# A change to a kernel

A Trainium2 kernel in raw Bass. Each change is traced through the code before it is run; then its result is given, and at the end why.

## The inputs

From the reference program:

~~~python
kernel_name = 'mk_gnn_preln_d1_gnn_r8_5a9f36'
_drawn_inputs = setup_inputs
def setup_inputs(seed: int=0):
    np.random.seed(seed)
    _w = jnp.asarray
    def _rec_inputs():
        import jax
        import jax.numpy as jnp
        _gk = jax.random.key(seed)
        x = -0.000202 + 1 * jax.random.normal(jax.random.fold_in(_gk, 1), (6250, 64), jnp.float32)
        src = jax.random.randint(jax.random.fold_in(_gk, 2), (200000,), 0, 6250, jnp.int32)
        dst = jax.random.randint(jax.random.fold_in(_gk, 3), (200000,), 0, 6250, jnp.int32)
        _o = jnp.argsort(dst, stable=True)
        src = src[_o]
        dst = dst[_o]
        return (x, src, dst)
    x, src, dst = _rec_inputs()
    def _L0_gnn_setup():
        import jax, jax.numpy as jnp
        import numpy as np
        N_NODES = 12500
        N_EDGES = 200000
        D = 64
        def _ngcf_conv(x, W1, W2, src, dst, n_nodes):
            ones = jnp.ones(src.shape[0], dtype=x.dtype)
            deg_out = jnp.clip(jax.ops.segment_sum(ones, src, num_segments=n_nodes), 1.0)
            deg_in = jnp.clip(jax.ops.segment_sum(ones, dst, num_segments=n_nodes), 1.0)
            norm = jax.lax.rsqrt(deg_out[src] * deg_in[dst])
            h_src = x[src]
            h_dst = x[dst]
            msg = (h_src @ W1 + h_src * h_dst @ W2) * norm[:, None]
            agg = jax.ops.segment_sum(msg, dst, num_segments=n_nodes)
            return x @ W1 + agg
        key = jax.random.key(seed)
        ks = jax.random.split(key, 8)
        s = 1.0 / np.sqrt(D)
        return {'x': jax.random.normal(ks[0], (N_NODES, D), dtype=jnp.float32), 'edge_src': jax.random.randint(ks[1], (N_EDGES,), 0, N_NODES, dtype=jnp.int32), 'edge_dst': jax.random.randint(ks[2], (N_EDGES,), 0, N_NODES, dtype=jnp.int32), 'W1_1': jax.random.normal(ks[3], (D, D), dtype=jnp.float32) * s, 'W2_1': jax.random.normal(ks[4], (D, D), dtype=jnp.float32) * s, 'W1_2': jax.random.normal(ks[5], (D, D), dtype=jnp.float32) * s, 'W2_2': jax.random.normal(ks[6], (D, D), dtype=jnp.float32) * s}
    _L0_gnn_all = _L0_gnn_setup()
    _L0_gnn_in = {k: v for k, v in _L0_gnn_all.items() if k in ('W1_1', 'W2_1', 'W1_2', 'W2_2')}
    del _L0_gnn_all
    return {'x': x, 'src': src, 'dst': dst, 'L0_gnn_W1_1': _L0_gnn_in['W1_1'], 'L0_gnn_W2_1': _L0_gnn_in['W2_1'], 'L0_gnn_W1_2': _L0_gnn_in['W1_2'], 'L0_gnn_W2_2': _L0_gnn_in['W2_2']}
def setup_inputs(seed=0):
    import zlib
    import numpy as np
    out = dict(_drawn_inputs(seed))
    spreads = {}
    factors = {}
    for name, (base, spread) in spreads.items():
        noise = np.random.default_rng([zlib.crc32(name.encode()), seed]).standard_normal(out[name].shape)
        drawn = base * np.exp(spread * noise) if base else spread * noise
        out[name] = jnp.asarray(drawn.astype(out[name].dtype))
    for name, factor in factors.items():
        out[name] = (out[name] * factor).astype(out[name].dtype)
    return out
~~~

## The kernel

This version passes the check below. Parts that the changes do not touch are left out, as marked.

~~~python
from contextlib import ExitStack
import numpy as np
import concourse.bass as bass
from concourse import mybir
ACT = mybir.ActivationFunctionType
ALU = mybir.AluOpType
AX = mybir.AxisListType
BF16 = mybir.dt.bfloat16
FP16 = mybir.dt.float16
FP8 = mybir.dt.float8e4
FP8E5 = mybir.dt.float8e5
F32 = mybir.dt.float32
I16 = mybir.dt.int16
I32 = mybir.dt.int32
U8 = mybir.dt.uint8
N, E, F = 6250, 200000, 64
T = 49
NP = T * 128
HC = 1584
D = 3
CH = T + 1
W = 2088
GW = 168
GD = GW * D
NG = 13
WG = 17
WP = WG * 128
# ... lines 28 to 30 left out
SLOTS, XS = 128, 144
CHUNK = 500
CHUNKS = E // CHUNK
EP = 205056
FAR = 1 << 20
KM = 8192
# ... lines 37 to 39 left out
NB = 3
UW = 24
BW = 8
UB = UW // BW
RES = NG - 1 - NB
EPS = 1e-05
MADE = list(range(NB, NG)) + list(range(NB))
UNITS = [(g, k) for g in MADE for k in range((GW if g < NG - 1 else W - GW * (NG - 1)) // UW)]
# ... lines 48 to 55 stand in the diff
    return T if g == NG - 1 else GD * (g + 1) // 128
def host_arrays(x, src, dst, w11, w21, w12, w22):
    x = np.asarray(x)
    src, dst = np.asarray(src), np.asarray(dst)
    sd = np.zeros((EP, 2), np.int32)
    sd[:, 0], sd[:, 1] = np.arange(EP) % 128, FAR
    sd[:E, 0], sd[:E, 1] = src, dst
    dl = np.full((CHUNKS + 6, CHUNK), FAR, np.int32)
    dl.reshape(-1)[:E] = dst
    sh = np.full((128, HC), 1 << 14, np.int32)
# ... lines 66 to 70 left out
    ws = [np.concatenate([np.asarray(a), np.asarray(b)], 0) for a, b in ((w11, w21), (w12, w22))]
    return {
        "sd": sd, "dl": dl, "lasts": np.ascontiguousarray(dl[:CHUNKS, CHUNK - 1].reshape(1, CHUNKS)), "srch": sh,
        "xr": np.ascontiguousarray(xr.reshape(T, 128, F).transpose(1, 0, 2)).reshape(128, T * F),
        "xt": xt, "w": np.ascontiguousarray(np.concatenate(ws, 1)), "cst": constants(),
    }
C_ID, C_Q = 0, 128
C_X = C_Q + WG
C_G = C_X + 1
C_END = C_G + NG
# ... lines 81 to 87 stand in the diff
class Count:
    def __init__(self, sem):
        self.sem, self.n = sem, 0
    def up(self, instruction):
        instruction.then_inc(self.sem, 1)
        self.n += 1
        return self.n
SEQ = list(range(RES, NG - 1)) + list(range(RES)) + [NG - 1]
ORDER = [(1, g) for g in range(NG)] + [(2, g) for g in SEQ]
AT = {x: i for i, x in enumerate(ORDER)}
KNOWN = tiles_done(NG - 4)
ROWS = ((0, 25), (25, CH))
ND, NX = 4, 6
# ... lines 101 to 106 left out
def features_at(layer, t):
    pieces = FIRST_PIECES if layer == 1 else SEGMENTS
    return 1 + next(i for i, (a, b) in enumerate(pieces) if a <= t < b) + (NF1 if layer == 2 else 0)
def row_tiles(g):
    return (0 if g == 0 else tiles_done(g - 1)), tiles_done(g)
def out_n(g):
    return min(group_windows(g) * D, N - g * GD)
def stores_before(g):
    return 0 if g == NG - 1 else sum(h < NG - 1 and h % NB == g % NB for h in MADE[:MADE.index(g)])
JOBS = [(0,)] + [(u, u + 1) for u in range(1, NU - 1, 2)]
# ... lines 117 to 159 stand in the diff
PIECE = 4 * UW
def build(nc, sd, dl, lasts, srch, xr, xt, w, cst, out):
    ctx = ExitStack()
    def sb(name, shape, dt):
        return ctx.enter_context(nc.sbuf_tensor(name, shape, dt))
    def sem(name):
        return ctx.enter_context(nc.semaphore(name))
    def scratch(name, shape, dt):
# ... lines 168 to 181 stand in the diff
    C = sb("C", [128, C_END], F32)
    wt = sb("wt", [128, 2 * F], F32)
    il = sb("il", [128, 128], BF16)
    i8 = sb("i8", [128, 3 * R8], BF16)
# ... lines 186 to 188 left out
    powers = sb("powers", [128, 2 * R8], I16)
# ... lines 190 to 193 left out
    LAST = group_windows(NG - 1)
    S = sb("S", [128, 4 * NP + 4 * CH * LAST], FP8)
    hT = S[:, 0:4 * NP].bitcast(F32)
    AL = S[:, 4 * NP:4 * NP + 4 * CH * LAST]
# ... lines 198 to 209 left out
    v_lo = take_oh(VB * 2 * UW * R8, BF16, 2).rearrange("p (j x) -> p j x", j=VB)
    a_t = take_oh(2 * WP, BF16, 2)
    hi_t = take_oh(WP, BF16, 2)
    p1_q, p2_q, val_q = (take_oh(128 * KEPT, BF16, 2) for _ in range(3))
    oh_at[0] = 0
    gqs = {i: take_oh(T * 2 * F, FP16, 2).rearrange("p (t f) -> p t f", f=2 * F) for i in (1, 2)}
    dinv = take_oh(ND * GD, F32, 4).rearrange("p (b d) -> p b d", b=ND)
    Yt, Ut = (take_oh(2 * GD, F32, 4).rearrange("p (b d) -> p b d", b=2) for _ in range(2))
    xo = OH[:, 0:NX * 4 * GD].bitcast(F32).rearrange("p (b d) -> p b d", b=NX)
    g2_bytes = OH[:, T * 4 * F:2 * T * 4 * F]
# ... lines 220 to 226 stand in the diff
    xi = sb("xi", [128, 6], I32)
    sd8 = sb("sd8", [128, 2], I32)
    io = sb("io", [128, GD], FP16)
    ring = sb("ring", [128, RING, UB * CH], F32)
    xoh = sb("xoh", [128, 2, GD], FP16)
# ... lines 232 to 235 left out
    def cols(n):
        used[0] += n
        assert used[0] <= SM
        return sm[:, used[0] - n:used[0]]
    tmp = cols(128)
    hist = cols(T).bitcast(I32)
    digit = [cols(T).bitcast(I32) for _ in range(2)]
    deg, deg_o = cols(T), cols(T)
    below = [cols(WG) for _ in range(2)]
    negative_q, near_q, both = cols(WG), cols(WG), cols(WG)
    word, word_i, total_w = cols(WG), cols(WG).bitcast(I32), cols(WG)
    deg_d = cols(D * WG).bitcast(I32)
    deg_i = cols(D * WG)
    r_i, r_o, r_n = cols(D * WG), cols(T), cols(T)
# ... lines 250 to 256 stand in the diff
    inv, gm, s2 = cols(1), cols(1), cols(1)
    checks, looked = cols(NG), cols(GW).bitcast(U8)
    worst, total = cols(1), cols(3)
    PS = ctx.enter_context(nc.psum_tensor("PS", [128, 8 * 512], F32))
# ... lines 261 to 273 left out
    g_sd = lay(2 * TP * 2 * XS, I32, 4)
# ... lines 275 to 277 left out
    PT3 = TP * 128
    rel, wq = (lay(3 * XS, BF16, 2) for _ in range(2))
    marks = [xoh[:, j, :].bitcast(BF16) for j in range(2)]
    valid = marks[1]
# ... lines 282 to 288 stand in the diff
    rows_flat = rows[:, :, :].rearrange("p t f -> p (t f)")
    xsq = AB[:, 2 * AW:2 * AW + 4 * T * F].bitcast(F32).rearrange("p (t f) -> p t f", f=F)
    rf, ri = row[:, :], row[:, :].bitcast(I32)
    g_sd3 = g_sd.rearrange("p (w n) -> p w n", w=2 * TP)
    gs = g_sd.rearrange("p (w n c) -> p w n c", n=XS, c=2)
    gs_16 = g_sd.bitcast(I16).rearrange("p (w n c) -> p w n c", n=XS, c=4)[:, :, 0:128, 0]
    s_last, s_cst, s_idf, s_w, s_x = (sem(f"s_{x}") for x in ("last", "cst", "idf", "w", "x"))
    s_dst, s_dv = sem("s_dst"), sem("s_dv")
    s_key = [sem(f"s_key{i}") for i in range(5)]
    s_gt = [sem(f"s_gt{i}") for i in range(3)]
    s_dinv = [sem(f"s_dinv{i}") for i in range(ND)]
    s_xt = [sem(f"s_xt{i}") for i in range(NX)]
    s_aw = [sem(f"s_aw{i}") for i in range(NB)]
    s_ar = [[sem(f"s_ar{i}{h}") for h in range(2)] for i in range(NB)]
    s_out = [sem(f"s_out{i}") for i in range(NX)]
    g_cst, g_xg = sem("g_cst"), sem("g_xg")
    g_row = [[sem(f"g_row{i}{j}") for j in range(NPART)] for i in range(2)]
    g_x8 = [sem(f"g_x8{i}") for i in range(2)]
    v_own, v_oh, v_tab, v_part, v_neg, v_diag = (sem(f"v_{x}") for x in ("own", "oh", "tab", "part", "neg", "diag"))
    v_idx = [sem(f"v_idx{i}") for i in range(2)]
    v_sub, v_var, v_rn, v_norm, v_idb = (sem(f"v_{x}") for x in ("sub", "var", "rn", "norm", "idb"))
    v_key, v_top, v_w8, v_e8, v_off, v_x8 = (sem(f"v_{x}") for x in ("key", "top", "w8", "e8", "off", "x8"))
    v_degi, v_dinv, v_dego, v_dro = (sem(f"v_{x}") for x in ("degi", "dinv", "dego", "dro"))
# ... lines 312 to 314 left out
    a_in, a_part, a_chunk, a_below, a_v = (sem(f"a_{x}") for x in ("in", "part", "chunk", "below", "v"))
    a_sq, a_root, a_tr, a_h0, a_h, a_a, a_gq = (sem(f"a_{x}") for x in ("sq", "root", "tr", "h0", "h", "a", "gq"))
    a_y, a_e, a_g = (sem(f"a_{x}") for x in ("y", "e", "g"))
    p_tr, p_v, p_h0, p_a, p_h, p_l = (sem(f"p_{x}") for x in ("tr", "v", "h0", "a", "h", "l"))
# ... lines 319 to 342 left out
    def by_window(x):
        return x.rearrange("p (w j) -> p w j", j=D)
    def proj(i):
        return bank(3 + i % 2)
    def sync(e):
        def load_roots(i):
            layer, g = ORDER[i]
            n, b = group_windows(g) * D, i % ND
            if i == 0:
                e.wait_ge(s_dv, 16)
# ... lines 353 to 359 stand in the diff
                e.wait_ge(s_gt[0], 16)
                e.wait_ge(p_half, 2 * NG)
            if k >= NX:
                e.wait_ge(s_out[b], 16 * (k // NX))
            mo = out_n(g)
            e.dma_start(xo[0:F, b, 0:mo], xt[:, g * GD:g * GD + mo]).then_inc(s_xt[b], 16)
# ... lines 366 to 369 left out
        def spill(g):
            e.wait_ge(a_a, LAST_OF[g] + 1)
            e.dma_start(a_dram[g], a_buf(g).bitcast(I32)).then_inc(s_aw[g % NB], 16)
        def reload(i, half):
            layer, g = ORDER[i + NB]
            e.wait_ge(p_half, 2 * i + half + 1)
            if layer == 1:
                if half:
                    e.wait_ge(v_chk, i + 1)
                else:
                    e.wait_ge(s_aw[g % NB], 64)
            c_ = slice(GW * ROWS[half][0], GW * ROWS[half][1])
            e.dma_start(a_buf(g).bitcast(I32)[:, c_], a_dram[g][:, c_]).then_inc(s_ar[g % NB][half], 16)
        def store(g):
            k, mo = SEQ.index(g), out_n(g)
            e.wait_ge(v_o, k + 1)
            e.dma_start(out[:, g * GD:g * GD + mo], xo[0:F, k % NX, 0:mo]).then_inc(s_out[k % NX], 16)
        e.dma_start(l_i, lasts.to_broadcast([128, CHUNKS])).then_inc(s_last, 16)
        e.dma_start(C[:, C_Q:C_END], cst[:, C_Q:C_END]).then_inc(s_cst, 16)
        e.dma_start(rows_flat, xr).then_inc(s_x, 16)
        e.dma_start(C[:, 0:C_Q], cst[:, 0:C_Q]).then_inc(s_idf, 16)
        e.dma_start(wt[:, :], w).then_inc(s_w, 16)
        for g in MADE[0:4]:
            spill(g)
        e.wait_ge(v_idx[1], NPART)
        e.dma_start(first_dram.rearrange("(w q) a -> q (w a)", w=WG), i1[:, 1, :],
                    allow_slow_non_contiguous=True).then_inc(s_key[1], 16)
# ... lines 397 to 403 stand in the diff
        e.wait_ge(v_dinv, 1)
        e.dma_start(dinv_dram.rearrange("a (w q j) -> (a q) w j", w=WG, j=D),
                    r_i.rearrange("p (w j) -> p w j", j=D)).then_inc(s_dv, 16)
        e.wait_ge(v_top, 1)
        e.dma_start(top_dram.rearrange("a b -> b a"), top[0:1, :]).then_inc(s_key[3], 16)
        e.wait_ge(s_key[3], 16)
        e.dma_start(key8, bass.AP(tensor=top_dram.tensor, offset=top_dram.offset,
                                  ap=[[1, 8], [0, 128 // 8], [1, 1]])).then_inc(s_key[4], 16)
# ... lines 412 to 419 left out
        e.wait_ge(p_a, NU)
# ... lines 421 to 448 left out
    def gpsimd(e):
# ... lines 450 to 460 left out
        e.iota(io[:, :].rearrange("p (j w) -> p j w", j=D), [[1, D], [D, GW]], base=0, channel_multiplier=0, allow_small_or_imprecise_dtypes=True).then_inc(g_cst, 1)
        def gather(k, p):
            table, to = ((dl, chunks), (sd, g_sd3))[k]
            e.wait_ge(v_idx[k], p + 1)
            if p >= 2:
                if k:
                    e.wait_ge(a_in, p - 1)
                else:
                    e.wait_ge(v_idx[1], p - 1)
            w0, w1 = PARTS[p]
            for j in range(w0, w1):
                e.indirect_dma_start(to[:, slot(p, j), :], None, table,
                                     bass.IndirectOffsetOnAxis(ap=i1[:, k, j:j + 1], axis=0)).then_inc(g_row[k][p], 16)
# ... lines 474 to 481 stand in the diff
        gather(1, 3)
        gather(0, 5)
        gather(1, 4)
        gather(1, 5)
        e.wait_ge(v_w8, 1)
        e.wait_ge(s_key[1], 16)
        e.indirect_dma_start(at8, None, first_dram, bass.IndirectOffsetOnAxis(ap=w8, axis=0)).then_inc(g_x8[0], 16)
# ... lines 489 to 497 left out
    def vector(e):
        own = Count(v_own)
        def then(instruction):
            e.wait_ge(v_own, own.up(instruction))
        def rsqrt(r, v, n, roots, last):
# ... lines 503 to 508 left out
            e.scalar_tensor_tensor(r, u, 1.5, r, ALU.add, ALU.mult).then_inc(last, 1)
            e.wait_ge(last, 1)
        def first_chunks():
            for j in range(*PARTS[0]):
                counted = own.up(e.tensor_scalar(marks[j - PARTS[0][0]][:, 0:CHUNKS], l_i, q3[:, j:j + 1], None, ALU.is_lt, ALU.add,
                                                 accum_out=below[0][:, j:j + 1]))
            e.wait_ge(v_own, counted)
            w_ = slice(*PARTS[0])
            e.tensor_copy(i1[:, 0, w_], below[0][:, w_]).then_inc(v_idx[0], 1)
        def first_edges():
            w0, w1 = PARTS[0]
            w_ = slice(w0, w1)
            e.wait_ge(g_row[0][0], 16 * (w1 - w0))
# ... lines 522 to 525 left out
            e.scalar_tensor_tensor(i1[:, 1, w_], below[0][:, w_], float(CHUNK), below[1][:, w_], ALU.mult, ALU.add).then_inc(v_idx[1], 1)
        def next_chunks(p):
            w_ = slice(*PARTS[p])
            e.wait_ge(a_chunk, p)
            e.tensor_scalar(i1[:, 0, w_], below[0][:, w_], -0.5, 0.5 * CHUNKS, ALU.mult, ALU.add).then_inc(v_idx[0], 1)
        def next_edges(p):
            w_ = slice(*PARTS[p])
            e.wait_ge(a_below, p)
            then(e.scalar_tensor_tensor(both[:, w_], below[0][:, w_], float(CHUNK), below[1][:, w_], ALU.mult, ALU.add))
            e.tensor_scalar(i1[:, 1, w_], both[:, w_], -0.5, 0.5 * CHUNK * (CHUNKS + 1), ALU.mult, ALU.add).then_inc(v_idx[1], 1)
        def key_views(p):
            w0, w1 = PARTS[p]
            n = w1 - w0
            return [x[:, 0:n * XS] for x in (rel, valid, wq)] + [s16[:, 0:n * 128], val_q[:, places(p)]]
        def split_slots(p):
            n = PARTS[p][1] - PARTS[p][0]
            rel_, valid_, wq_, s_, val_ = key_views(p)
            e.wait_ge(a_in, p + 1)
            if p:
                e.wait_ge(a_part, 3 * p)
            if p >= 3:
                e.wait_ge(p_v, jobs_until(p - 3))
            own.up(e.tensor_scalar(part16[:, 0, 0:n * 128], s_, 4, 7, ALU.logical_shift_right, ALU.bitwise_and))
            own.up(e.tensor_scalar(part16[:, 1, 0:n * 128], s_, 7, None, ALU.logical_shift_right))
            e.tensor_scalar(part16[:, 2, 0:n * 128], s_, 1, 7, ALU.logical_shift_right, ALU.bitwise_and).then_inc(v_part, 1)
            known = own.up(e.tensor_scalar(valid_, rel_, float(D), None, ALU.is_lt))
            odd = own.up(e.tensor_scalar(val_.bitcast(I16), s_, 1, None, ALU.bitwise_and))
            return known, odd
# ... lines 554 to 560 stand in the diff
            bits = own.up(e.tensor_scalar(wq_.bitcast(I16), rel_, 1024.0, 16256.0 - 896.0, ALU.mult, ALU.add))
            e.wait_ge(v_own, shift)
            e.tensor_tensor(val_.rearrange("p (w n) -> p w n", n=128), rel_.rearrange("p (w n) -> p w n", n=XS)[:, :, 0:128],
                            val_.rearrange("p (w n) -> p w n", n=128), ALU.mult).then_inc(v_tab, 1)
            return bits
        def count_slots(p, bits):
# ... lines 567 to 574 stand in the diff
            then(e.tensor_scalar(mean[:, t0:t1], mean[:, t0:t1], 1.0 / F, None, ALU.mult))
        def norm_subtract(k):
            t0, t1 = HALVES[k]
            e.tensor_tensor(xc[:, t0:t1, :], xc[:, t0:t1, :], per_node(mean[:, t0:t1], t1 - t0), ALU.subtract).then_inc(v_sub, 1)
        def norm_variance(k):
            t0, t1 = HALVES[k]
            e.wait_ge(a_sq, k + 1)
            then(e.tensor_reduce(var[:, t0:t1], xsq[:, t0:t1, :], AX.X, ALU.add))
        def norm_scale(k):
            t0, t1 = HALVES[k]
# ... lines 585 to 604 stand in the diff
                            .to_broadcast([128, UW // 2, T, 2]), ALU.is_equal).then_inc(v_oh, 1)
        def low_one_hots(u, first):
            n0 = (UNITS[u][1] - first) * UW
            job = job_of(u)
            v0 = JOBS[job].index(u) * UW * R8
            e.wait_ge(a_v, job + 1)
            e.tensor_tensor(oh_lo[:, u % OB, :].rearrange("p (w a b c) -> p w a b c", a=R8, b=R8 // 2, c=2),
                            u_lo[:, n0 * R8 * 2:(n0 + UW) * R8 * 2].rearrange("p (w a c) -> p w a c", a=R8, c=2).unsqueeze(3)
                            .to_broadcast([128, UW, R8, R8 // 2, 2]),
                            v_lo[:, job % VB, v0:v0 + UW * R8].rearrange("p (w b c) -> p w b c", b=R8 // 2, c=2).unsqueeze(2)
                            .to_broadcast([128, UW, R8, R8 // 2, 2]), ALU.mult).then_inc(v_oh, 1)
        def digits_of(words, n, to):
            own.up(e.tensor_scalar(to[0], words, 255, None, ALU.bitwise_and))
            own.up(e.tensor_scalar(to[1], words, 8, 255, ALU.logical_shift_right, ALU.bitwise_and))
            then(e.tensor_scalar(to[2], words, 16, None, ALU.logical_shift_right))
        def degrees_in():
            d3 = deg_d.rearrange("p (w j) -> p w j", j=D)
            e.wait_ge(v_own, own.n)
            then(e.tensor_copy(word_i, word))
            digits_of(word_i, WG, [d3[:, :, j] for j in range(D)])
            then(e.tensor_tensor(total_w, d3[:, :, 0], d3[:, :, 1], ALU.add))
            e.tensor_scalar(deg_i, deg_d, 1.0, None, ALU.max).then_inc(v_degi, 1)
# ... lines 627 to 639 stand in the diff
            high = own.up(e.tensor_scalar(hi8i, sd8[:, 0:1], 7, None, ALU.logical_shift_right))
            then(e.tensor_tensor(rel8, sd8[:, 1:2], q8, ALU.subtract))
            then(e.tensor_scalar(late, rel8, float(D), float(FAR), ALU.is_ge, ALU.mult))
            own.up(e.tensor_copy(lo8, lo8i))
            own.up(e.tensor_copy(hi8, hi8i))
            own.up(e.tensor_scalar(ok8, rel8, float(D), None, ALU.is_lt))
            then(e.tensor_tensor(dst8, sd8[:, 1:2], late, ALU.add))
            e.tensor_tensor(off8, dst8.to_broadcast([128, NG]), C[:, C_G:C_G + NG], ALU.subtract).then_inc(v_off, 1)
            e.tensor_scalar(x_lo, il[:, :], lo8, None, ALU.is_equal).then_inc(v_x8, 1)
            e.tensor_scalar(x_hi, il[:, 0:T], hi8, ok8, ALU.is_equal, ALU.mult).then_inc(v_x8, 1)
        def spread_tables():
            e.tensor_scalar(idb[:, :], il[:, :], ip[:, :], None, ALU.is_equal).then_inc(v_idb, 1)
            e.memset(minus_big[:, :], -BIG).then_inc(v_diag, 1)
            for k, to in enumerate((diag_1, diag_2)):
                e.scalar_tensor_tensor(to[:, :].rearrange("p (w k) -> p w k", k=R8),
                                       il[:, :].unsqueeze(2).to_broadcast([128, 128, R8]), ip[:, :],
                                       powers[:, k * R8:(k + 1) * R8].bitcast(BF16).unsqueeze(1).to_broadcast([128, 128, R8]),
                                       ALU.is_equal, ALU.mult).then_inc(v_diag, 1)
        e.wait_ge(g_cst, 7)
        for b in range(OB):
            ones = own.up(e.memset(hi_unit(b)[:, :, T, :], 1.0))
        spread_tables()
        e.wait_ge(s_last, 16)
# ... lines 663 to 669 stand in the diff
        first_edges()
        norm_mean(1)
        next_chunks(2)
        next_chunks(3)
        norm_subtract(0)
# ... lines 675 to 678 left out
        count_slots(0, bits)
        factors = first = 0
        for u in range(NU):
            g, k = UNITS[u]
# ... lines 683 to 722 stand in the diff
                if k == k0:
                    factors, first = low_factors(g, k0, k1), k0
            e.wait_ge(v_own, max(factors, ones))
            low_one_hots(u, first)
        def degrees_out():
            e.wait_ge(p_h, NU + 1)
            with nc.allow_low_precision(reason="sums of whole numbers below 2^24"):
                then(e.tensor_reduce(hist, bank(7)[:, 0:UB * CH].rearrange("p (b s) -> p s b", b=UB)[:, 0:T, :], AX.X, ALU.add))
            own.up(e.tensor_scalar(digit[0], hist, 8, None, ALU.logical_shift_right))
# ... lines 732 to 758 left out
        def check_entries(g):
            n = 4 * group_windows(g)
            if NB <= g < NG - 1:
                e.wait_ge(s_ar[g % NB][1], 16 * (g // NB))
# ... lines 763 to 766 left out
            e.tensor_scalar(looked[:, 0:n], a_buf(g)[:, T * n:(T + 1) * n].bitcast(U8), 1.0, None, ALU.mult, ALU.max,
                            accum_out=checks[:, g:g + 1]).then_inc(v_chk, 1)
        def scale(i):
# ... lines 770 to 775 left out
            e.wait_ge(s_dinv[i % ND], 16 * (i // ND + 1))
            e.wait_ge(v_t, i + 1)
            e.tensor_tensor(T_[0:F], T_[0:F], dinv[0:F, i % ND, 0:n], ALU.mult).then_inc(v_m, 1)
# ... lines 779 to 787 left out
        def sorted_check():
            e.wait_ge(s_dst, 16)
            e.scalar_tensor_tensor(not_sorted[:, 0:1563], dst_i[:, 0:1563], 1.0, dst_i[:, 1:1564], ALU.mult, ALU.is_gt,
                                   accum_out=bad[:, 0:1]).then_inc(v_sort, 1)
        def largest_row():
            e.memset(row[:, 4:132], 1.0).then_inc(v_two, 1)
            e.wait_ge(a_g, KNOWN)
            e.tensor_reduce(gm, row_sums[:, 0:KNOWN], AX.X, ALU.max).then_inc(v_gm, 1)
# ... lines 796 to 838 left out
        e.wait_ge(p_a, NU)
# ... lines 840 to 876 left out
    def scalar(e):
# ... lines 878 to 883 left out
        def chunk_signs(p):
            w0, w1 = PARTS[p]
# ... lines 886 to 889 left out
            for j in range(w0, w1):
                made = e.activation(signs[:, j - w0, 0:CHUNKS], l_i, ACT.Sign, bias=near_q[:, j:j + 1], accum_out=below[0][:, j:j + 1])
            made.then_inc(a_chunk, 1)
        def edge_signs(p, step=None):
            w0, w1 = PARTS[p]
# ... lines 895 to 900 left out
            if p == 3 and not step:
                e.wait_ge(a_chunk, 5)
            if not step:
                e.wait_ge(g_row[0][p], 16 * (w1 - w0))
            for j in range(w0, w1) if step is None else [w0 + step]:
# ... lines 906 to 932 stand in the diff
                e.activation(to[:, places(p)].bitcast(I16), part16[:, 2, 0:n], ACT.Copy,
                             scale=128.0 * (k + 1), bias=128.0 * 127).then_inc(a_part, 1)
        def table_copies(p):
            w0, w1 = PARTS[p]
            n = (w1 - w0) * 128
            from_ = bank(6).bitcast(BF16)
            e.wait_ge(p_tr, p + 1)
            e.activation(hi_t[:, w0 * 128:w1 * 128], from_[:, 512:512 + n], ACT.Copy).then_inc(a_tr, 1)
            e.activation(a_t[:, 2 * w0 * 128:2 * w1 * 128].rearrange("p (w c) -> p w c", c=2),
                         from_[:, 0:n].unsqueeze(2).to_broadcast([128, n, 2]), ACT.Copy).then_inc(a_tr, 1)
        def spread(job):
# ... lines 944 to 946 left out
            e.wait_ge(p_v, job + 1)
            if job >= VB:
                e.wait_ge(v_oh, 2 * (JOBS[job - VB][-1] + 1))
            e.activation(v_lo[:, job % VB, 0:n], bank(6)[:, 0:n], ACT.Relu, bias=minus_big[:, :]).then_inc(a_v, 1)
        def h0_copy(job):
            t0 = 4 * job
            n = min(4, T - t0)
            e.wait_ge(p_h0, job + 1)
            e.activation(hT[0:F, t0 * 128:(t0 + n) * 128], bank(H0_BANK.get(job, 6))[0:F, 0:n * 128], ACT.Copy).then_inc(a_h0, 1)
        def evict(u):
# ... lines 957 to 962 left out
            if k == 0 and stores_before(g):
                e.wait_ge(s_aw[g % NB], 16 * stores_before(g))
            e.activation(a_words(g)[:, :, k * UW:(k + 1) * UW].rearrange("p s (b w) -> p b s w", b=UB),
                         sums(u)[:, :, 0:BW, :].rearrange("p b x s -> p b s x"), ACT.Copy, scale=BYTE).then_inc(a_a, 1)
        e.wait_ge(s_last, 16)
        e.wait_ge(v_neg, 1)
        for p in range(1, 5):
            chunk_signs(p)
        edge_signs(1)
# ... lines 972 to 987 stand in the diff
                spread(JOB_AT.index(u))
            if u in (8, 9):
# ... lines 990 to 999 stand in the diff
                h0_copy(H0_AT.index(u))
            evict(u)
        def high_half(layer, i):
            t0, t1 = (FIRST_PIECES if layer == 1 else SEGMENTS)[i]
# ... lines 1004 to 1018 left out
        def relu(g):
            n = group_windows(g) * D
            e.wait_ge(p_e, g + 1)
            e.activation(hT[0:F, g * GD:g * GD + n], proj(g)[0:F, 0:n], ACT.Relu).then_inc(a_e, 1)
        def scale_rows(g):
# ... lines 1024 to 1027 left out
            for t in range(t0, t1):
                e.activation(rows[:, t, :], bank(5)[:, (t - t0) * F:(t - t0 + 1) * F], ACT.Copy, scale=r_o[:, t:t + 1],
                             accum_out=row_sums[:, t:t + 1]).then_inc(a_g, 1)
        late = len(H0_AT)
# ... lines 1032 to 1066 left out
    def tensor(e):
        def table_transposes(p):
            n = PARTS[p][1] - PARTS[p][0]
            to = bank(6).bitcast(BF16)
            if p:
                e.wait_ge(a_tr, 2 * p)
                e.wait_ge(a_v, jobs_before(TURN_AT[p]))
            else:
                e.wait_ge(v_idb, 1)
            e.wait_ge(a_part, 3 * p + 1)
            for k in range(2):
                for j in range(n):
                    made = e.transpose(to[:, 512 * k + 128 * j:512 * k + 128 * (j + 1)], part_q[:, k, 128 * j:128 * (j + 1)], idb[:, :])
# ... lines 1080 to 1086 stand in the diff
                e.wait_ge(v_diag, 3)
            else:
                e.wait_ge(a_v, job)
            e.wait_ge(a_tr, 2 * max([1] + [p + 1 for p in range(1, NPART) if TURN_AT[p] <= u]))
            if u > H0_AT[0]:
                e.wait_ge(a_h0, len([x for x in H0_AT if x < u]))
            pieces = runs(job)
            for i, (tile, q0, n, at_) in enumerate(pieces):
# ... lines 1095 to 1098 left out
                for table, diag in ((p1_q, diag_1), (p2_q, diag_2)):
                    made = e.matmul(to, lhsT=table[:, t_], rhs=diag[:, q0 * R8:(q0 + n) * R8].rearrange("p (w k) -> p w k", k=R8),
                                    start=False, stop=i == len(pieces) - 1 and table is p2_q, skip_group_check=True)
            made.then_inc(p_v, 1)
        def h0_transposes(job):
            t0 = 4 * job
            if job == 0:
                e.wait_ge(v_norm, 2)
                e.wait_ge(a_tr, 2 * NPART)
            elif H0_BANK.get(job, 6) == 6:
                e.wait_ge(a_h0, job)
            if job in H0_BANK:
                e.wait_ge(a_v, NJ)
                e.wait_ge(a_a, NU if H0_BANK[job] < 3 else NU - 1)
            else:
                e.wait_ge(a_v, jobs_before(H0_AT[job] + 1))
            for j in range(min(4, T - t0)):
                made = e.transpose(bank(H0_BANK.get(job, 6))[0:F, j * 128:(j + 1) * 128], rows[:, t0 + j, :], idf)
            made.then_inc(p_h0, 1)
# ... lines 1118 to 1121 left out
        def count_sources(u):
            e.wait_ge(a_h, u + 1)
            e.matmul(bank(7)[:, 0:UB * CH], lhsT=idf, rhs=ring[:, u % RING, :], start=u == 0, stop=u == NU - 1,
                     skip_group_check=True).then_inc(p_h, 1)
        def windows(u):
# ... lines 1127 to 1130 left out
            for j in range(UW):
                x = j % BW
                to = sums(u)[:, j // BW, x::BW - x, :]
                made = e.matmul(to, lhsT=oh_lo[:, u % OB, j * 64:(j + 1) * 64].bitcast(FP8E5),
                                rhs=hi[:, j // 2, :, j % 2].unsqueeze(1).to_broadcast([128, 2, CH]),
# ... lines 1136 to 1142 stand in the diff
                if u == TURN_AT[p]:
                    table_transposes(p)
            if u in JOB_AT:
                spread_weights(JOB_AT.index(u))
            if u in H0_AT:
                h0_transposes(H0_AT.index(u))
# ... lines 1149 to 1157 stand in the diff
        def keep_on(n):
            for _ in range(n):
                e.matmul(bank(1), lhsT=idb[:, :], rhs=idb[:, :].unsqueeze(1).to_broadcast([128, 4, 128]), start=True, stop=True)
        def aggregate(i, a, b):
            layer, g = ORDER[i]
            n = group_windows(g) * D
            if a == 0:
                if i == 0:
                    e.wait_ge(a_a, NU)
                if i >= 3:
                    e.wait_ge(v_t, i - 2)
            for s in range(a, b):
                for half in range(2):
                    if s == ROWS[half][0]:
                        if layer == 1 and NB <= g < NG - 1:
                            e.wait_ge(s_ar[g % NB][half], 16 * (g // NB))
                        if layer == 2 and g < RES:
                            e.wait_ge(s_ar[g % NB][half], 16 * (RES // NB + g // NB + 1))
# ... lines 1176 to 1178 left out
                made = e.matmul(acc(i)[:, 0:n], lhsT=gqs[layer][:, s, :], rhs=a_bytes(g, s), start=s == 0, stop=False)
                if s in (HALVES[0][1] - 1, T - 1):
                    made.then_inc(p_half, 1)
# ... lines 1182 to 1200 left out
        def transpose_rows(g):
# ... lines 1202 to 1205 left out
            for t in range(t0, t1):
                made = e.transpose(bank(5)[:, (t - t0) * F:(t - t0 + 1) * F], hT[0:F, t * 128:(t + 1) * 128],
                                   C[0:F, C_ID:C_ID + F])
            made.then_inc(p_g, 1)
# ... lines 1210 to 1314 left out
    NF = PT * FB
# ... lines 1316 to 1349 left out
    def slow_tensor(e):
        def sums_of(start, stop):
            for b in range(T // PT):
                made = e.matmul(bank(b)[:, 0:NF], lhsT=soh, rhs=near[:, b * NF:(b + 1) * NF], start=start, stop=stop)
# ... lines 1354 to 1378 left out
    def slow_vector(e):
        def then(instruction):
            instruction.then_inc(t_vv, 1)
            take(e, t_vv)
# ... lines 1383 to 1424 left out
        for layer in (1, 2):
# ... lines 1426 to 1432 left out
            with e.Fori(0, HC) as c:
# ... lines 1434 to 1438 left out
                e.tensor_tensor(near3, msg.unsqueeze(1).to_broadcast([128, T, FB]),
                                shi.unsqueeze(2).to_broadcast([128, T, FB]), ALU.mult).then_inc(t_vp, 1)
# ... lines 1441 to 1469 left out
    def both_ways(e, fast, slow, last=None):
# ... lines 1471 to 1480 left out
    with ctx, nc.Block() as block:
        @block.vector
        def _(e):
            both_ways(e, vector, slow_vector)
        @block.scalar
        def _(e):
            both_ways(e, scalar, slow_scalar)
        @block.tensor
        def _(e):
            both_ways(e, tensor, slow_tensor)
        @block.gpsimd
        def _(e):
            both_ways(e, gpsimd, slow_gpsimd)
        @block.sync
        def _(e):
            both_ways(e, sync, slow_sync, stored)
def kernel(x, src, dst, L0_gnn_W1_1, L0_gnn_W2_1, L0_gnn_W1_2, L0_gnn_W2_2):
# ... lines 1498 to 1502 left out
    args = [nc.dram_tensor(k, v.shape, mybir.dt.from_np(v.dtype), kind="ExternalInput").ap() for k, v in arrays.items()]
    args.append(nc.dram_tensor("out_0_dram", (F, N), F32, kind="ExternalOutput").ap())
# ... lines 1505 to 1507 left out
~~~

## The check

Each version is built for the chip and then run in the instruction-level simulator with its race detector on. The run must end, and the outputs must be finite and agree with the reference within bounds. A version can fail by a data race, a semaphore race, a deadlock, NaN or inf, wrong values, a read of memory that it has not written, or a refusal by the build. The simulator fills memory that was never written with NaN and refuses most reads of bytes that still belong to an earlier tile.

## Change 1, to the kernel above

~~~diff
--- before.py
+++ after.py
@@ -48,8 +48,9 @@
 NU = len(UNITS)
 FIRST_OF = {g: min(u for u, x in enumerate(UNITS) if x[0] == g) for g in MADE}
 LAST_OF = {g: max(u for u, x in enumerate(UNITS) if x[0] == g) for g in MADE}
-PARTS = ((3, 5), (5, 8), (8, 11), (11, 14), (14, 17), (0, 3))
+PARTS = ((0, 2), (2, 5), (5, 8), (8, 11), (11, 14), (14, 17))
 NPART = len(PARTS)
+TURNED = GW * NB
 def group_windows(g):
     return min(GW, W - g * GW)
 def tiles_done(g):
@@ -81,7 +82,8 @@
 def constants():
     c = np.zeros((128, C_END), np.float32)
     c[:, C_ID:C_ID + 128] = np.eye(128)
-    c[:, C_Q:C_Q + WG] = D * (128 * np.arange(WG)[None, :] + np.arange(128)[:, None])
+    made = 128 * np.arange(WG)[None, :] + np.arange(128)[:, None]
+    c[:, C_Q:C_Q + WG] = D * np.where(made < W, (made + TURNED) % W, made)
     c[:, C_X] = SLOTS + np.arange(128) % (XS - SLOTS)
     c[:, C_G:C_G + NG] = GD * np.arange(NG)
     return c
@@ -117,43 +119,37 @@
 NJ = len(JOBS)
 def job_of(u):
     return (u + 1) // 2
-KEYS_AT = (0, 5, 15, 28, 39, 47)
-TURN_AT = (0, 5, 16, 29, 40, 48)
+KEYS_AT = (0, 4, 18, 29, 40, 51)
+TURN_AT = (0, 5, 18, 29, 40, 51)
 VB = 3
 def job_units():
-    out = [-1, -1, -1]
+    out = [-1, -1, 1]
     for j in range(3, NJ):
-        g, k = UNITS[JOBS[j][-1]]
-        turned = TURN_AT[parts_for(g, k, k + 1) - 1]
-        out.append(max(out[-1] + 1, JOBS[j][0] - 4, turned if turned == TURN_AT[1] else turned + 2))
+        out.append(max(out[-1] + 1, JOBS[j][0] - 4, TURN_AT[parts_for(JOBS[j][-1] + 1) - 1] + 2))
     return out
 def jobs_before(u):
     return sum(x < u for x in JOB_AT)
-KEPT = 10
+KEPT = 9
 def place_of(t):
     p = next(i for i, (a, b) in enumerate(PARTS) if a <= t < b)
-    return t - PARTS[0][0] if p == 0 else 1 + 3 * (p % 3) + t - PARTS[p][0]
+    return 3 * (p % 3) + t - PARTS[p][0]
 def places(p):
     t0 = place_of(PARTS[p][0])
     return slice(128 * t0, 128 * (t0 + PARTS[p][1] - PARTS[p][0]))
 def jobs_until(p):
-    replaced = [t for t in range(*PARTS[p]) if place_of(t)]
-    return 1 + max(j for j in range(NJ) if any(t in replaced for t, *_ in runs(j)))
+    return 1 + max(j for j in range(NJ) if any(PARTS[p][0] <= t < PARTS[p][1] for t, *_ in runs(j)))
 def runs(job):
     out, at = [], 0
     for u in JOBS[job]:
-        g, k = UNITS[u]
-        for w in range(g * GW + k * UW, g * GW + (k + 1) * UW):
+        for w in range(u * UW, (u + 1) * UW):
             if out and out[-1][0] == w // 128 and out[-1][1] + out[-1][2] == w % 128:
                 out[-1][2] += 1
             else:
                 out.append([w // 128, w % 128, 1, at])
             at += 1
     return out
-def parts_for(g, k0, k1):
-    last = g * GW + k1 * UW - 1
-    first = g * GW + k0 * UW
-    return 1 + max(p for p, (a, b) in enumerate(PARTS) if any(a <= t < b for t in range(first // 128, last // 128 + 1)))
+def parts_for(units):
+    return 1 + max(p for p, (a, b) in enumerate(PARTS) if a <= (units * UW - 1) // 128)
 JOB_AT = job_units()
 PIECES = {g: ((0, 4), (4, 7)) if g < NG - 1 else ((0, 3),) for g in MADE}
 PIECES[MADE[0]] = ((0, 2), (2, 5), (5, 7))
@@ -168,14 +164,14 @@
         return nc.dram_tensor(name, shape, dt, kind="Internal").ap()
     a_dram = scratch("a_dram", [NG - 1, 128, CH * GW], I32)
     dinv_dram = scratch("dinv_dram", [1, WP * D], F32)
-    key_dram = scratch("key_dram", [1, WP], F32)
+    key_dram = scratch("key_dram", [1, 128 * 8], F32)
     top_dram = scratch("top_dram", [8, 1], F32)
     first_dram = scratch("first_dram", [WP, 1], I32)
     g_dram = [scratch(f"g_dram{i}", [NP, 2 * F], FP16) for i in range(2)]
     slow_dram = scratch("slow_dram", [NP, F], F32)
-    SUMS_AT = (0, 0, 3, 12, 23, 31)
-    INPUTS_AT = (0, 2, 11, 24, 35, 43)
-    H0_AT = (52, 56, 60, 64, 68, 72, 76, 80)
+    SUMS_AT = (0, 0, 4, 15, 26, 37)
+    INPUTS_AT = (0, 0, 12, 23, 34, 45)
+    H0_AT = (55, 59, 63, 67, 71, 75, 79, 83)
     H0_BANK = {len(H0_AT) + j: b for j, b in enumerate((6, 3, 4, 5, 2))}
     RING = 3
     OB = 3
@@ -220,7 +216,7 @@
     dst_i = g2_bytes[:, 0:4 * HC].bitcast(I32)
     not_sorted = g2_bytes[:, 4 * HC:6 * HC].bitcast(BF16)
     rows = sb("rows", [128, T, F], F32)
-    SM = 1250
+    SM = 1258
     sm = sb("sm", [128, SM], F32)
     i1 = sb("i1", [128, 2, WG], I32)
     row = sb("row", [1, 132], F32)
@@ -250,7 +246,7 @@
     bad = cols(5)
     key, key8, q8, rel8, late, dst8 = cols(WG), cols(1), cols(1), cols(1), cols(1), cols(1)
     lo8, hi8, ok8 = cols(1), cols(1), cols(1)
-    top, off8 = cols(8), cols(NG)
+    top, tops, off8 = cols(8), cols(8), cols(NG)
     w8, at8, e8, q8i, lo8i, hi8i = (xi[:, j:j + 1] for j in range(6))
     mean, var = cols(T), cols(T)
     row_sums = mean
@@ -282,7 +278,7 @@
     s16 = lay(PT3, I16, 2)
     part16 = lay(3 * PT3, I16, 2).rearrange("p (k x) -> p k x", k=3)
     part_q = lay(2 * PT3, BF16, 2).rearrange("p (k x) -> p k x", k=2)
-    keys = AL[0:1, 0:4 * WP].bitcast(F32)
+    keys = AL[0:1, 0:4 * 128 * 8].bitcast(F32)
     idf = C[:, C_ID:C_ID + 128]
     q3 = C[:, C_Q:C_Q + WG]
     xc = rows[:, :, :]
@@ -353,7 +349,8 @@
                 e.wait_ge(v_oh, 2 * NU)
             if i >= ND:
                 e.wait_ge(v_m, i - ND + 1)
-            e.dma_start(dinv[0:F, b, 0:n], dinv_dram[:, g * GD:g * GD + n].to_broadcast([F, n])).then_inc(s_dinv[b], 16)
+            d0 = FIRST_OF[g] * UW * D
+            e.dma_start(dinv[0:F, b, 0:n], dinv_dram[:, d0:d0 + n].to_broadcast([F, n])).then_inc(s_dinv[b], 16)
         def load_input(k):
             g, b = SEQ[k], k % NX
             if k == 0:
@@ -397,7 +394,7 @@
         spill(MADE[4])
         spill(MADE[5])
         e.wait_ge(v_key, 1)
-        e.dma_start(key_dram.rearrange("a (q w) -> (a q) w", w=WG), key).then_inc(s_key[0], 16)
+        e.dma_start(key_dram.rearrange("a (q w) -> (a q) w", w=8), tops).then_inc(s_key[0], 16)
         e.wait_ge(s_key[0], 16)
         e.wait_ge(p_tr, NPART)
         e.dma_start(keys, key_dram).then_inc(s_key[2], 16)
@@ -474,8 +471,8 @@
         gather(0, 0)
         gather(0, 1)
         gather(1, 0)
+        gather(1, 1)
         gather(0, 2)
-        gather(1, 1)
         gather(0, 3)
         gather(1, 2)
         gather(0, 4)
@@ -554,7 +551,7 @@
         def weigh_slots(p, known, odd):
             rel_, valid_, wq_, s_, val_ = key_views(p)
             e.wait_ge(v_own, known)
-            masked = own.up(e.scalar_tensor_tensor(rel_, rel_, 0.875, valid_, ALU.add, ALU.mult))
+            masked = own.up(e.tensor_tensor(rel_, rel_, valid_, ALU.mult))
             e.wait_ge(v_own, odd)
             shift = own.up(e.tensor_scalar(val_, val_.bitcast(I16), 255.0 * 32, 32.0, ALU.mult, ALU.add))
             e.wait_ge(v_own, masked)
@@ -567,8 +564,10 @@
             w0, w1 = PARTS[p]
             rel_, valid_, wq_, s_, val_ = key_views(p)
             e.wait_ge(v_own, bits)
-            then(e.tensor_tensor(wq_.bitcast(I16), wq_.bitcast(I16), valid_, ALU.mult))
-            own.up(e.tensor_reduce(word[:, w0:w1], wq_.rearrange("p (w n) -> p w n", n=XS), AX.X, ALU.add))
+            for j in range(w1 - w0):
+                w_ = slice(j * XS, (j + 1) * XS)
+                own.up(e.scalar_tensor_tensor(wq_[:, w_], wq_[:, w_], 1.0, valid_[:, w_], ALU.mult, ALU.mult,
+                                              accum_out=word[:, w0 + j:w0 + j + 1]))
         def norm_mean(k):
             t0, t1 = HALVES[k]
             then(e.tensor_reduce(mean[:, t0:t1], xc[:, t0:t1, :], AX.X, ALU.add))
@@ -585,20 +584,19 @@
             e.scalar_tensor_tensor(xc[:, t0:t1, :], xc[:, t0:t1, :], 0.0, per_node(r_n[:, t0:t1], t1 - t0),
                                    ALU.max, ALU.mult).then_inc(v_norm, 1)
         def low_factors(g, k0, k1):
-            w0, n = g * GW + k0 * UW, (k1 - k0) * UW
+            w0, n = (FIRST_OF[g] + k0) * UW, (k1 - k0) * UW
             shape = [128, n, R8, 2]
             e.wait_ge(v_oh, 2 * (FIRST_OF[g] + k0) + 1)
-            e.wait_ge(a_tr, 2 * parts_for(g, k0, k1))
+            e.wait_ge(a_tr, 2 * parts_for(FIRST_OF[g] + k1))
             return own.up(e.tensor_tensor(u_lo[:, 0:n * R8 * 2].rearrange("p (w s c) -> p w s c", s=R8, c=2),
                                           i8[:, 0:2 * R8].rearrange("p (s c) -> p s c", c=2).unsqueeze(1).to_broadcast(shape),
                                           a_t[:, 2 * w0:2 * (w0 + n)].rearrange("p (w c) -> p w c", c=2).unsqueeze(2)
                                           .to_broadcast(shape), ALU.is_equal))
         def high_one_hots(u):
-            g, k = UNITS[u]
-            w0 = g * GW + k * UW
+            w0 = u * UW
             if u >= OB:
                 e.wait_ge(p_a, u - OB + 1)
-            e.wait_ge(a_tr, 2 * parts_for(g, k, k + 1) - 1)
+            e.wait_ge(a_tr, 2 * parts_for(u + 1) - 1)
             e.tensor_tensor(hi_unit(u)[:, :, 0:T, :],
                             il2.unsqueeze(1).to_broadcast([128, UW // 2, T, 2]),
                             hi_t[:, w0:w0 + UW].rearrange("p (w c) -> p w c", c=2).unsqueeze(2)
@@ -627,13 +625,16 @@
             e.wait_ge(v_degi, 1)
             then(e.tensor_tensor(total_w, total_w, d3[:, :, 2], ALU.add))
             own.up(e.tensor_reduce(bad[:, 1:2], total_w, AX.X, ALU.max))
-            e.scalar_tensor_tensor(key, total_w, float(KM), q3, ALU.mult, ALU.add).then_inc(v_key, 1)
+            then(e.scalar_tensor_tensor(key, total_w, float(KM), q3, ALU.mult, ALU.add))
+            e.max(tops, key).then_inc(v_key, 1)
         def extra_windows():
             e.wait_ge(s_key[4], 16)
             then(e.tensor_copy(q8i, key8))
             then(e.tensor_scalar(q8i, q8i, KM - 1, None, ALU.bitwise_and))
             then(e.tensor_copy(q8, q8i))
-            e.tensor_scalar(w8, q8, 1.0 / D, 0.25, ALU.mult, ALU.add).then_inc(v_w8, 1)
+            then(e.tensor_scalar(late, q8, float(D * TURNED), float(W), ALU.is_lt, ALU.mult))
+            then(e.scalar_tensor_tensor(late, q8, 1.0 / D, late, ALU.mult, ALU.add))
+            e.tensor_scalar(w8, late, 0.25 - TURNED, None, ALU.add).then_inc(v_w8, 1)
         def extra_edges():
             e.wait_ge(g_x8[1], 16)
             low = own.up(e.tensor_scalar(lo8i, sd8[:, 0:1], 127, None, ALU.bitwise_and))
@@ -663,7 +664,7 @@
         e.wait_ge(s_cst, 16)
         e.tensor_scalar(near_q, q3, -1.0, 0.5, ALU.mult, ALU.add).then_inc(v_neg, 1)
         first_chunks()
-        e.tensor_scalar(negative_q, q3, -1.0, None, ALU.mult).then_inc(v_neg, 1)
+        e.tensor_scalar(negative_q, q3, -1.0, 0.875, ALU.mult, ALU.add).then_inc(v_neg, 1)
         next_chunks(1)
         e.wait_ge(s_x, 16)
         norm_mean(0)
@@ -683,40 +684,40 @@
             for p in range(1, NPART):
                 if p > 1 and u == SUMS_AT[p] + 6:
                     next_edges(p)
-                if u == 5 and p == 1:
-                    norm_subtract(1)
                 if u == KEYS_AT[p]:
                     known, odd = split_slots(p)
                 if u == KEYS_AT[p] + (p > 1):
                     bits = weigh_slots(p, known, odd)
                 if u == KEYS_AT[p] + 2 * (p > 1):
                     count_slots(p, bits)
-            if u == 14:
+            if u == 4:
+                norm_subtract(1)
+            if u == 16:
                 next_chunks(5)
             if u in (12, 13):
                 norm_variance(u - 12)
             if u == 14:
                 e.tensor_scalar(var, var, 1.0 / F, EPS, ALU.mult, ALU.add).then_inc(v_var, 1)
-            if u == 18:
+            if u == 24:
                 e.wait_ge(v_var, 1)
                 rsqrt(r_n, var, T, 1, v_rn)
-            if u == 19:
+            if u == 25:
                 norm_scale(0)
-            if u == 21:
+            if u == 27:
                 norm_scale(1)
-            if u == 50:
+            if u == 54:
                 degrees_in()
-            if u == 54:
+            if u == 57:
                 rsqrt(r_i, deg_i, D * WG, 2, v_dinv)
-            if u == 57:
+            if u == 60:
                 e.wait_ge(s_key[2], 16)
                 e.max(top[0:1, :], keys).then_inc(v_top, 1)
-            if u == 63:
+            if u == 66:
                 extra_windows()
-            if u == 69:
+            if u == 72:
                 e.wait_ge(g_x8[0], 16)
                 e.tensor_tensor(e8, at8, C[:, C_X:C_X + 1], ALU.add).then_inc(v_e8, 1)
-            if u == 77:
+            if u == 79:
                 extra_edges()
             high_one_hots(u)
             for k0, k1 in PIECES[g]:
@@ -906,27 +907,32 @@
                 made = e.activation(signs[:, j - w0, :], chunks[:, slot(p, j), :], ACT.Sign, bias=near_q[:, j:j + 1], accum_out=below[1][:, j:j + 1])
             if j == w1 - 1:
                 made.then_inc(a_below, 1)
-        def key_inputs(p):
+        def key_inputs(p, step=None):
             w0, w1 = PARTS[p]
             n = w1 - w0
             s0 = slot(p, w0)
-            e.wait_ge(g_row[1][p], 16 * n)
-            if p == 0:
-                e.wait_ge(v_neg, 2)
-            else:
-                e.wait_ge(v_part, p)
-                e.wait_ge(v_tab, p)
-            e.activation(s16[:, 0:n * 128].rearrange("p (w n) -> p w n", n=128), gs_16[:, s0:s0 + n, :], ACT.Copy)
-            for j in range(n):
+            if not step:
+                e.wait_ge(g_row[1][p], 16 * n)
+                if p == 0:
+                    e.wait_ge(v_neg, 2)
+                else:
+                    e.wait_ge(v_part, p)
+                    e.wait_ge(v_tab, p)
+                e.activation(s16[:, 0:n * 128].rearrange("p (w n) -> p w n", n=128), gs_16[:, s0:s0 + n, :], ACT.Copy)
+            for j in range(n) if step is None else ((), (0, 1), (2,))[step]:
                 made = e.activation(rel[:, j * XS:(j + 1) * XS], gs[:, s0 + j, :, 1], ACT.Relu, bias=negative_q[:, w0 + j:w0 + j + 1])
-            made.then_inc(a_in, 1)
-        def key_parts(p):
+            if step in (None, 2):
+                made.then_inc(a_in, 1)
+        def key_parts(p, step=None):
             w0, w1 = PARTS[p]
             n = (w1 - w0) * 128
-            e.wait_ge(v_part, p + 1)
-            if p:
-                e.wait_ge(p_tr, p)
-            e.activation(part_q[:, :, 0:n], part16[:, 0:2, 0:n], ACT.Copy).then_inc(a_part, 1)
+            if not step:
+                e.wait_ge(v_part, p + 1)
+                if p:
+                    e.wait_ge(p_tr, p)
+                e.activation(part_q[:, :, 0:n], part16[:, 0:2, 0:n], ACT.Copy).then_inc(a_part, 1)
+            if step == 0:
+                return
             if p >= 3:
                 e.wait_ge(p_v, jobs_until(p - 3))
             for k, to in enumerate((p1_q, p2_q)):
@@ -972,16 +978,20 @@
         key_inputs(0)
         key_parts(0)
         table_copies(0)
-        for j in range(VB):
+        for j in range(2):
             spread(j)
         for u in range(NU):
             for p in range(1, NPART):
                 if p > 1 and SUMS_AT[p] <= u < SUMS_AT[p] + 3:
                     edge_signs(p, u - SUMS_AT[p])
-                if u == INPUTS_AT[p]:
+                if p == 1 and u == INPUTS_AT[p]:
                     key_inputs(p)
-                if u == KEYS_AT[p] - 1:
+                if p > 1 and INPUTS_AT[p] <= u < INPUTS_AT[p] + 3:
+                    key_inputs(p, u - INPUTS_AT[p])
+                if p == 1 and u == KEYS_AT[p] - 1:
                     key_parts(p)
+                if p > 1 and KEYS_AT[p] - 2 <= u < KEYS_AT[p]:
+                    key_parts(p, u - KEYS_AT[p] + 2)
                 if u == TURN_AT[p]:
                     table_copies(p)
             if u in JOB_AT:
@@ -990,10 +1000,10 @@
                 square(u - 8)
             if u == 10:
                 chunk_signs(5)
-            if u == 14:
+            if u == 20:
                 e.wait_ge(v_var, 1)
                 square_root(var, T)
-            if u == 50:
+            if u == 53:
                 e.wait_ge(v_degi, 1)
                 square_root(deg_i, D * WG)
             if u in H0_AT:
@@ -1080,7 +1090,7 @@
             made.then_inc(p_tr, 1)
         def spread_weights(job):
             u = JOB_AT[job]
-            parts = parts_for(*(UNITS[JOBS[job][-1]][0], UNITS[JOBS[job][-1]][1], UNITS[JOBS[job][-1]][1] + 1))
+            parts = parts_for(JOBS[job][-1] + 1)
             e.wait_ge(v_tab, parts)
             e.wait_ge(a_part, 3 * parts)
             if job == 0:
@@ -1136,7 +1146,7 @@
                                 start=x == 0, stop=x == BW - 1, skip_group_check=True)
             made.then_inc(p_a, 1)
         table_transposes(0)
-        for j in range(VB):
+        for j in range(2):
             spread_weights(j)
         for u in range(NU):
             for p in range(1, NPART):
@@ -1149,9 +1159,10 @@
             if u == 1:
                 e.wait_ge(s_idf, 16)
             windows(u)
-            if u:
-                count_sources(u - 1)
+            if u > 1:
+                count_sources(u - 2)
         extra_sources()
+        count_sources(NU - 2)
         count_sources(NU - 1)
         for job in H0_BANK:
             h0_transposes(job)
~~~

### Trace

1. Hunks in order.
- `PARTS` becomes (0,2),(2,5)…(14,17); `TURNED`=504 is added.
- `C_Q` is permuted. `KEYS_AT`, `TURN_AT`, `job_units`, `KEPT`, `place_of`, `jobs_until`, `runs` and `parts_for` are rewritten.
- `key_dram` has 1024 entries; `SUMS_AT`, `INPUTS_AT`, `H0_AT` move; `SM`+8; `tops` is new; `keys` shrinks.
- `load_roots` reads from `d0`; the key DMA sends `tops`; `gather(1, 1)` comes earlier.
- The 0.875 moves into `negative_q`; `count_slots` uses `accum_out`.
- `low_factors` and `high_one_hots` index by unit; `extra_windows` maps a window back to its position.
- Norm, degree and key work changes units.
- Scalar `key_inputs` and `key_parts` are split in steps; the prologue spreads two jobs instead of three.
- `count_sources` lags two units.

2. Permutation. NU=87: groups 3..11 are units 0..62, group 12 is 63..65, groups 0..2 are 66..86. Position m holds window (m+504)%2088. Unit 0 starts at 504, which is 168·3. Unit 63 starts at 1512, giving 2016, which is 168·12. Unit 66 starts at 1584, giving 0. So `w0 = u * UW` names the right window in every unit. `load_roots` takes `d0 = FIRST_OF[g] * UW * D`, matching the position order of `dinv_dram`. `first_dram` is also in position order.

3. Is `w8` the position? For q8=0: late=2088, then 2088, then 1584.25, so 1584. For q8=1512: late=0, then 504, then 0.25, so 0. The .25 keeps either rounding direction right. Padding windows have total 0 and cannot enter the top eight of the populated windows. `late` is rewritten only in `extra_edges`, later on the same engine and behind waits. Closed.

4. Tops. `key` is [128,17], and `then(...)` waits before `e.max(tops, key)`, whose only increment is `v_key`. The DMA moves 128×8 into 1024 entries, and `keys` holds 4096 bytes. The global top eight are within the union of the per-partition top eights. Keys stay distinct through q and far below 2^24. `SM` grows by exactly the eight columns of `tops`.

5. Numbers. rel is now relu(dst−q+0.875): 0.875, 1.875, 2.875 for real rows, and 3.875 or more beyond, all exact near 3. `valid` tests < 3, and `masked` gives the former masked values. Bits: 0.875·1024+15360=16256, which is bf16 1.0; the next two are 256 and 65536. Invalid slots hold a small number times 0. Is the sum the same? `word` is an fp32 `accum_out` of values with total at most 144·65536, below 2^24. The other `scalar_tensor_tensor` with `accum_out` uses `is_gt` and counts, so the accumulator adds. bf16 inputs and output in SBUF are legal. `wait_ge(v_own, bits)` covers wq, and `degrees_in` waits `own.n` before reading `word`.

6. Places. Part 0 uses places 0,1; part 3 uses 0..2; part 4 overwrites part 1's 3..5; part 5 overwrites part 2's 6..8. KEPT=9 fits. `jobs_until(0)`: tile 1 ends at position 255 in unit 10, job 5, so 6. `jobs_until(1)`: 639, unit 26, job 13, so 14. `jobs_until(2)`: 1023, unit 42, job 21, so 22. Both `split_slots` and step 1 of `key_parts` wait these on p_v. Closed.

7. JOB_AT: −1, −1, 1, 2, 3, then job 5 = max(4,5,7)=7, 8, 9, 11, 13, … 2j−5. Job 13 needs part 2: max(20,21,20)=21. The last, job 43, is at 81. Values from 1 on are distinct, so `index(u)` is right. Job 2 at u=1 serves units 3 and 4.

8. First trips. Scalar u=0 runs `key_inputs(1)`, waiting g_row[1][1]=48, v_part 1, v_tab 1. `gather(1, 1)` waits v_idx[1]=2. The p=1 `next_edges` is not among the loop's calls, and the prologue lines that could hold it are left out; `gather(0, 2)` is not needed for it, since `edge_signs(1)` needs only `gather(0, 1)`. Scalar u=3 waits v_part 2, made by vector at the top of u=4. Vector unit 3 needs p_a 1 and a_v 3, and `spread(2)` ran at scalar u=1. `spread(4)` at u=3 needs v_oh 6, already met. No cycle.

9. Part 1: tensor u=5 waits a_part 4 and a_v 5, both from scalar by u=3. Vector u=7 calls `low_factors` with `parts_for(11)`=2, so a_tr 4, made at scalar u=5. Job 5 at tensor u=7 waits v_tab 2 (vector u=4) and a_part 6. `spread(5)` needs v_oh 10. Runs.

10. A stepped part: scalar u=16, step 0, waits v_part 3, set by vector at u=18. Does vector reach it? Unit 17 needs p_a 15 and a_v 10; job 9 was spread at scalar 13, and scalar has already evicted unit 15. `split_slots(2)` needs a_in 3, from step 2 at u=14. `next_chunks(5)` needs a_chunk 5, from u=10. Likewise 27/29, 38/40 and 49/51: unit 50 needs job 25, spread at 45. In step 0 of `key_inputs` the tuple is empty but `made` is not touched. Steps 1 and 2 write three columns, and a_in rises once. a_part still rises 1+2.

11. Sums and inputs: `next_edges` at vector 10, 21, 32, 43; scalar sums end at 6, 17, 28, 39; inputs start at 12, 23, 34, 45. The gathers between wait only on those earlier values. `low_factors` at u=25 needs part 2 (turn 18), u=42 part 3 (29), u=56 part 4 (40), u=73 part 5 (51). All are earlier.

12. Bank 6. H0_AT is now odd, like JOB_AT: does u=55 collide? Tensor issues `spread_weights(30)`, then `h0_transposes(0)` waits `jobs_before(56)`=31, so job 30 has been read; scalar also spreads before `h0_copy`. `spread_weights` at 57 waits a_h0 1. At 59 the same order repeats, with a_h0 1 before and a_v 33 after. At 29 and 51, transposes come before the job, guarded by `a_tr`. Closed.

13. Late work. `count_slots(5)` is at 53, `degrees_in` at 54. Scalar 53 waits v_degi; vector unit 53 needs p_a 51 and job 27, spread at 49. `rsqrt` at 57 follows. `keys` are read by `e.max` at 60, while group 12's storage is first evicted at 63. `windows(63)` needs one-hots that vector issues after that max, and VectorE is strict FIFO by the Trainium skill's page "TensorE: Matmul & The Clock Gate". FIFO issue is not by itself a data fence; however `extra_windows` at 66 is too late to serve, so the fence would be in left-out lines of `evict` or `windows`. The max has also raised v_top before high one-hots of units 61..63 complete in order. This access remains the least firmly closed. Group 0 at unit 66 waits for group 9's spill, which at most needs v_top from vector 60.

14. Is `spread`'s region order for `h0_copy(0)` kept? It follows `spread(30)`, which waits v_oh 110, after vector's unit 54 and so after `degrees_in` waited for the last `word`.

15. Lagged counts. With RING=3, slot u%3 is reused by u+3. `count_sources(u)` is issued after `windows(u+2)`, before `windows(u+3)`, which evict u+3 needs anyway. Whatever the left-out ring wait, counts 0..u−3 are reachable before evict u. At the tail counts 0..84 are done in the loop, then extra, 85 and 86. `start` is at 0 and `stop` at 86; NU+1 increments in total match `degrees_out` if `extra_sources` gives one, as it must already.

16. Forecast. No cycle, lost overwrite guard or wrong index was found. The riskiest new access is `h0_transposes` sharing a unit with `spread_weights` in bank 6, closed by `e.wait_ge(a_v, jobs_before(H0_AT[job] + 1))`; the tighter keys reuse at 60 against 63 is the residual doubt. The version should pass.

Verdict before the run: it passes the check (chance of passing: 80 in 100).

### Result

The version failed with a data race.

~~~text
RaceCondition: Single-core race (core 0)
WRITE(S) without proper synchronization with prior op READ(S) which is Activation instruction #212, but this WRITE is only synchronized with Activation instructions through #208. The current op is SDMA packets on HWDGE queue of SP (qSPDynamicHW) engines 0 (#13 on engine 0).
Prior Instruction I-2130 : ACT Activation out=[dt.int16@OH_set+19344:[[20880, 128], [1, 384]]] in=[dt.int16@S_set+13772:[[19744, 128], [1, 384]], 16256, 256, 0] func=ActivationFunctionType.Copy  update:S[a_part]++1
Current Instruction I-7413 :  SP DMACopy wait:S[p_tr]>=6 out=[dt.float32@S_set+6272:[[9872, 1], [1, 1024]]] in=[dt.float32@key_dram_set:[[1024, 1], [1, 1024]]] queue=qSPDynamicHW mode=Copy oob_is_err=True cce_op=AluOpType.bypass single_packet=False ant_dge_precooked=True  update:S[s_key2]+=16
~~~

## Trying a fix

The message names two accesses to `S`. The WRITE is SP's DMA of `key_dram` into `keys`, bytes 25088 to 29183. The READ is Activation #212, the second weight copy of `key_parts`, scale 256, bias 16256, whose input `part16[:, 2, 0:n]` starts at byte 27544. That DMA waits `p_tr` 6; `table_transposes(5)` waits only `a_part` 16, the `part_q` copy. `v_key` adds `a_v` 28 from vector unit 53, so `spread(27)` at scalar unit 49 is covered, likely #208. By the line `key_parts(p, u - KEYS_AT[p] + 2)`, step 0 runs at unit 49, the weight copies only at 50, behind `spread(27)`. The repair must order the DMA after `a_part` 18. A longer wait in `table_transposes` would also do, but only this DMA overwrites that input without such an order, so the wait belongs here. `split_slots` already waits `a_part` 3p.

~~~diff
--- before.py
+++ after.py
@@ -398,4 +398,5 @@
         e.wait_ge(s_key[0], 16)
         e.wait_ge(p_tr, NPART)
+        e.wait_ge(a_part, 3 * NPART)
         e.dma_start(keys, key_dram).then_inc(s_key[2], 16)
         e.wait_ge(v_dinv, 1)
~~~

Each of the six parts raises `a_part` three times, so 18 is reached exactly by the copy named in the message, at scalar unit 50. That copy waits `p_v` 22 and no later SP transfer: groups through `MADE[5]` are already spilled, so no cycle forms. `p_tr` 6 still guards `part_q`, and `degrees_in` waited for the last `word`. No space or other count changes. What remains is a fault hidden behind this one, for instance in the late key work or the lagged counts. Chance of passing: 80 in 100.

The patched version passed the check.

The run confirms that `a_part` 18 cures the race, and no second fault showed; the patched version was not run on a chip. The split steps and the lag stay, and only the `keys` transfer waits longer. The same wait in `table_transposes(5)` would also serve. The first cause says "waits only `a_part` 16"; that function also waits `a_tr` 10 and `a_v` 28, neither covering unit 50's copies. Its #208 reading rests on left-out lines.

## Why change 1 failed

An overwrite of bytes that an engine's instruction reads, by another engine or by a DMA that another engine issues, needs a wait, direct or through a chain of waits, that covers the last reader; this follows from the message and the code. Before the change, `key_parts(5)` ran whole at scalar unit 46, and `count_sources(46)`, with its wait for `a_h` 47, came before the transposes, which likely protected the copies. The Trainium skill's page "Trainium Architecture — The Big Picture" calls unsynchronised concurrent access to the same memory a real hazard.
On a chip, weights in partition 0 could be corrupted, though timing may hide it (not run).

The trace in hindsight. Step 4 sized `keys` ("`keys` holds 4096 bytes") and never asked who still reads those bytes. Step 13 looked only at later storage, and step 16 then found no "lost overwrite guard" and named the sharing of bank 6 as the riskiest new access, where the DMA into `keys` was the one that raced. Step 10 placed the split copies but counted only that "a_part still rises 1+2". Comparing the DMA's `p_tr` wait with `3 * p + 1` would have shown 16 against 18.

Step 15 checked the new lag only for ring reuse and the order and total of the counts, and missed that it could weaken an implied order elsewhere. At the transposes of part 5 the lagged counts prove only `a_h` 49. Going back to a lag of one would not suffice: it gives `a_h` 50, likely still before unit 50's copies, since the line that raises `a_h` is left out.

To carry over. When a multi-instruction stage is split over loop trips or a neighbouring wait is delayed, recheck every reuse of its buffers against the semaphore value of the last reader. A consumer's completion proves only the part of the stage that its engine had waited for by then, directly or through other waits.
